# A change to a kernel

A Trainium2 kernel in raw Bass. Each change is traced through the code before it is run; then its result is given, and at the end why.

## The inputs

From the reference program:

~~~python
kernel_name = 'mk_gnn_resnorm_d2_gnn_r64_b82a0f'
~~~

The reference program's inputs, by name, type and shape:

~~~text
x: float32 [100000, 64]
src: int32 [25000]
dst: int32 [25000]
edge_type_50: int32 [25000]
L0_gnn_W1: float32 [64, 64]
L0_gnn_b1: float32 [64]
L0_gnn_W2: float32 [64, 64]
L0_gnn_b2: float32 [64]
L0_gnn_gamma: float32 [64]
L0_gnn_beta: float32 [64]
L0_gnn_eps: float32 [1]
L1_gnn_w0_rel: float32 [50, 4, 16, 16]
L1_gnn_w0_root: float32 [64, 64]
L1_gnn_b0: float32 [64]
L1_gnn_w1_rel: float32 [50, 4, 16, 16]
L1_gnn_w1_root: float32 [64, 64]
L1_gnn_b1: float32 [64]
L1_gnn_w2_rel: float32 [50, 64, 64]
L1_gnn_w2_root: float32 [64, 64]
L1_gnn_b2: float32 [64]
~~~

## The kernel

This version passes the check below. Parts that the changes do not touch are left out, as marked.

~~~python
import numpy as np
import concourse.bass as bass
from concourse import mybir
from contextlib import ExitStack
F32 = mybir.dt.float32
BF16 = mybir.dt.bfloat16
I32 = mybir.dt.int32
ALU = mybir.AluOpType
ACT = mybir.ActivationFunctionType
AX = mybir.AxisListType
N, E, D, R = 100000, 25000, 64, 50
L = 3
P = 128
T = 8
TE = -(-E // (P * T)) * T
EP = P * TE
PE_FULL = E // TE
GE = TE // T
TS = -(-(E // P + R) // T) * T
NS = P * TS
# ... lines 21 to 26 left out
W = T * D
REC = 4
WD = D + REC
BIG = 1 << 23
BINS = 10
DIGIT = 5
RADIX = 1 << DIGIT
PASSES = -(-(N - 1).bit_length() // DIGIT)
# ... lines 35 to 40 stand in the diff
def pairs(n):
    return [list(range(i, min(i + 2, n))) for i in range(0, n, 2)]
SLOT_STEPS = pairs(GS)
SUM_STEPS = pairs(GE)
STEPS = len(SLOT_STEPS) + len(SUM_STEPS)
MIXED = L * STEPS
# ... lines 47 to 53 left out
def norm_round(stage, i, us):
    return i * width(stage) + us[0][0] if stage in ("mix", "fin") else i
def norm_cols(us):
    return slice(us[0][0] * T, us[0][0] * T + T * len(us))
# ... lines 58 to 61 left out
        self.sem, self.base = {}, {}
# ... lines 63 to 68 left out
    def at(self, name, stage, count):
        return self.base[name, stage] + count
def rounds(eng, n, u, body, last=P):
# ... lines 72 to 78 left out
def build(nc, x, src, dst, etype, W1, b1, W2, b2, gamma, beta, eps, w0_rel, w0_root, b0, w1_rel,
          w1_root, c1, w2_rel, w2_root, c2, out):
    ctx = ExitStack()
    with ctx:
        def sb(name, shape, dt=F32):
            return ctx.enter_context(nc.sbuf_tensor(name, shape, dt))
        def dram(name, shape, dt=F32):
            return nc.dram_tensor(name, shape, dt, kind="Internal").ap()
        def sem(name):
            return ctx.enter_context(nc.semaphore(name))
        src_x = dram("src_x", (EP, D))
        dst_x = dram("dst_x", (EP, D))
        dst_rows = [dram(f"dst_rows{l}", (EP, D)) for l in range(L)]
# ... lines 92 to 94 left out
        node_table = dram("node_table", (N, 1))
        edge_rec = dram("edge_rec", (E, 4), I32)
# ... lines 97 to 103 stand in the diff
        pick3 = sb("pick3", [P, P], BF16)
        fold = sb("fold", [P, D])
# ... lines 106 to 108 left out
        edge1 = sb("edge1", [P, TE])
# ... lines 110 to 115 left out
        root = [sb(f"root{l}", [P, P]) for l in range(L)]
# ... lines 117 to 119 left out
        bias3 = [sb(f"bias3_{k}", [P, W], BF16) for k in range(L + 1)]
# ... lines 121 to 132 left out
        last = sb("last", [P, TE])
        openk = sb("openk", [P, TE])
        slotf = sb("slotf", [P, TE])
# ... lines 136 to 152 left out
        relt = sb("relt", [HALF, 2])
# ... lines 154 to 156 left out
        endT = sb("endT", [D, P])
        carT = sb("carT", [D, P + 1])
        carry = sb("carry", [P, D])
# ... lines 160 to 162 left out
        vr = [sb(f"vr{u}", [P, W]) for u in range(U)]
        orow = [sb(f"orow{u}", [P, W]) for u in range(U)]
        ybn = sb("ybn", [P, GD * 6])
        mom = sb("mom", [P, 2, D])
        sums = sb("sums", [P, 12])
        st = sb("st", [P, U * T, 6])
        lns = sb("lns", [P, 6, U * T])
        lnb = sb("lnb", [P, U * T])
        st2 = sb("st2", [P, U * T, 6])
        lns2 = sb("lns2", [P, 6, U * T])
        lnb2 = sb("lnb2", [P, U * T])
# ... lines 174 to 179 left out
        ring_s = [sb(f"ring_s{h}", [P, W]) for h in range(2)]
        ring_d = [sb(f"ring_d{h}", [P, W]) for h in range(2)]
# ... lines 182 to 188 stand in the diff
        inv = sb("inv", [P, TS])
# ... lines 190 to 192 left out
        bank = [ctx.enter_context(nc.psum_tensor(f"bank{k}", [P, 512], F32)) for k in range(8)]
# ... lines 194 to 204 left out
        slots_t = [(aT[2], xT[2]), (aT[3], xT[3])]
        part = [vr[2], vr[3]]
        def edge_rows(a, g, n=1):
            return a.rearrange("(p t) d -> p (t d)", p=P)[:, bass.ds(g * W, W)]
# ... lines 209 to 213 left out
        def slot_view(l, g):
            return slot_rows[l].rearrange("(p t) w -> p t w", p=P)[:, g * T:(g + 1) * T, 0:D]
# ... lines 216 to 264 left out
        S, at = SG.sem, SG.at
# ... lines 266 to 275 left out
        s_wts = sem("weights_loaded")
# ... lines 277 to 292 left out
        s_key = sem("keys_moved")
        s_std = sem("y_std")
        slot_loaded = [sem(f"slot_loaded{h}") for h in range(RING)]
        fetched = [sem(f"fetched{h}") for h in range(RING)]
        s_turned, s_copied = sem("slots_turned"), sem("slots_copied")
        msg_sums, msg_ready = sem("msg_sums"), sem("msg_ready")
# ... lines 299 to 316 stand in the diff
            return d // 2, [(d % 2, P)]
# ... lines 318 to 320 left out
        def _(dve):
            steps = [0]
            def step(ins, name=None):
                steps[0] += 1
                ins.then_inc(s_dve, 1)
                dve.wait_ge(s_dve, steps[0])
                if name:
                    DV[name] = steps[0]
            tt, ts, stt, scan = dve.tensor_tensor, dve.tensor_scalar, dve.scalar_tensor_tensor, dve.tensor_tensor_scan
# ... lines 330 to 378 left out
                dve.tensor_copy(edge_s[0:n, :, 3], dsti[0:n, :]).then_inc(s_q["step"], 1)
# ... lines 380 to 406 left out
                dve.tensor_copy(reli[0:n, :], edge_s[0:n, :, 2]).then_inc(s_q["step"], 1)
# ... lines 408 to 430 left out
            step(stt(off[:, :], off[:, :], float(P), cross[:, :], ALU.mult, ALU.add))
            step(stt(off[:, :], off[:, :], -1.0, excl[:, :], ALU.add, ALU.subtract))
# ... lines 433 to 445 stand in the diff
            ts(long_open[:, :], bank[2][0:1, P:P + 1], 1.0, None, ALU.min)
# ... lines 447 to 471 left out
            def segment_sum(use):
                dve.wait_ge(S["agg_loaded"], at("agg_loaded", use, 16))
                with dve.Fori(0, D // 4) as i:
                    for k in range(4):
# ... lines 476 to 490 stand in the diff
                        for k in range(4):
                            col = aggv[:, :, bass.ds(i * 4 + k, 1)].rearrange("p t o -> p (t o)")
                            stt(col, openk[:, :], carry[:, bass.ds(i * 4 + k, 1)], col, ALU.mult, ALU.add).then_inc(S["carried"], 1)
                with dve.If(flag < 1):
                    short = orow[2][:, 0:SHORT * D].rearrange("p (t d) -> p t d", d=D)
                    tt(short, openk[:, 0:SHORT].unsqueeze(2).to_broadcast([P, SHORT, D]),
                       carry[:, :].unsqueeze(1).to_broadcast([P, SHORT, D]), ALU.mult).then_inc(S["carried"], 1)
                    dve.wait_ge(S["carried"], at("carried", use, 1))
                    tt(aggv[:, 0:SHORT, :], aggv[:, 0:SHORT, :], short, ALU.add).then_inc(S["carried"], 1)
                    dve.sem_inc(S["carried"], D - 2)
                dve.wait_ge(S["carried"], at("carried", use, D))
# ... lines 502 to 516 left out
                    dve.tensor_copy(xT[2 * b + 1][:, :], bank[4 * b + 2][:, :]).then_inc(s_e["copied"], 1)
# ... lines 518 to 556 left out
            for h in range(2):
# ... lines 558 to 564 stand in the diff
                    for j in range(T):
                        ins = dve.bn_stats(stats_[0:p, u * T + j, :], buf[u][0:p, j * D:(j + 1) * D])
                    ins.then_inc(S[seen], 1)
                c = lambda k: at(inner, stage, r * 4 + k)
                dve.wait_ge(S[seen], nth(seen, stage, i, us[-1][0]))
                me, m2e, mo, m2o = (stats_[:, q, k] for k in (1, 2, 4, 5))
                tt(small[:, 0, q], me, mo, ALU.add)
                tt(small[:, 1, q], me, mo, ALU.subtract)
                tt(small[:, 2, q], m2e, m2o, ALU.add).then_inc(S[inner], 1)
                dve.wait_ge(S[inner], c(1))
# ... lines 575 to 580 stand in the diff
                stt(nb[:, q], small[:, 0, q], -0.5, small[:, 5, q], ALU.mult, ALU.mult).then_inc(S[inner], 1)
                dve.wait_ge(S[inner], c(4))
                for u, p in us:
                    for j in range(T):
                        k = u * T + j
                        ins = ts(buf[u][0:p, j * D:(j + 1) * D], buf[u][0:p, j * D:(j + 1) * D], small[0:p, 5, k:k + 1],
                                 nb[0:p, k:k + 1], ALU.mult, ALU.add)
                    ins.then_inc(S[final], 1)
            LN1 = ("v_stats", "ln_step", "var_ready", "std_ready", "x1_ready")
            LN2 = ("v2_stats", "ln2_step", "var2_ready", "std2_ready", "out_ready")
            def sum_x(stage, i, us):
                for u, p in us:
                    if stage in FIRST:
                        dve.wait_ge(S["v2_ready"], free("v2_ready", stage, i, u))
                    else:
                        dve.wait_ge(S[f"stored{u}"], at(f"stored{u}", stage, 16 * (i + 1)))
                    dve.wait_ge(S["y_ready"], nth("y_ready", stage, i, u))
                    stt(vr[u][0:p, :], bank[2 * u][0:p, :], 0.0, xr[u][0:p, :], ALU.max, ALU.add).then_inc(S["v_ready"], 1)
                dve.wait_ge(S["v_ready"], nth_after_free("v_ready", stage, i, us[-1][0]))
# ... lines 600 to 603 left out
            def x1d(i, us):
                for u, p in us:
# ... lines 606 to 608 left out
                    stt(orow[u][:, :], xr[u][:, :], eps1[:, 0:1], agg_group(g), ALU.mult, ALU.add).then_inc(S["x0_ready"], 1)
# ... lines 610 to 613 left out
                dve.wait_ge(S[f"stored{u}"], at(f"stored{u}", "x1d", 16 + 16 * uses("x1d", u)))
# ... lines 615 to 621 stand in the diff
                    dve.wait_ge(S[sm], at(sm, stage, 16 * (i + 1)))
# ... lines 623 to 628 stand in the diff
                dense_out("dense", i, us)
            rounds(dve, DENSE_ONLY, U, dense, last=REST)
# ... lines 631 to 667 left out
            step(ins)
# ... lines 669 to 689 stand in the diff
                    row = slice(t * D, (t + 1) * D)
                    n = a * T + t
                    if t or g:
                        prev = sums[:, (t - 1) * D:t * D] if t else part[(a - 1) % 2][:, (T - 1) * D:T * D]
                        dve.wait_ge(joined, n)
                        ins = stt(sums[:, row], prev, keep[:, g * T + t:g * T + t + 1], rows[:, row], ALU.mult, ALU.add)
                    else:
# ... lines 697 to 733 stand in the diff
                    dve.wait_ge(S[f"scattered{u}"], at(f"scattered{u}", "fin", 16 + 16 * T * i))
                    dve.wait_ge(S[f"x1_loaded{u}"], at(f"x1_loaded{u}", "fin", 16 * (i + 1)))
                    tt(vr[u][:, :], agg[:, g * W:(g + 1) * W], aT[u][:, :], ALU.add).then_inc(S["v_final"], 1)
# ... lines 737 to 740 left out
        def _(sp):
# ... lines 742 to 767 left out
            for h in range(2):
                q = slice(h * D, (h + 1) * D)
                for tile, w in ((w1, W1), (w2, W2), (root[0], w0_root), (root[1], w1_root), (root[2], w2_root)):
                    sp.dma_start(tile[q, q], w[:, :]).then_inc(s_wts, 16)
                for tile, b in ((b1c, b1), (rootb[0], b0), (rootb[1], c1), (rootb[2], c2)):
                    sp.dma_start(tile[q, :], b.rearrange("(d o) -> d o", o=1)).then_inc(s_wts, 16)
# ... lines 774 to 787 stand in the diff
            with sp.Fori(0, GS) as g:
# ... lines 789 to 871 left out
            def load_slots(l, j):
                n = slot_no_of(l, j)
                if n >= RING:
                    sp.wait_ge(s_turned, n - RING + 1)
                if l:
                    m = slot_no_of(l - 1, j)
                    sp.wait_ge(base_out[m % 2], 16 * nth_use(m, 2))
# ... lines 879 to 885 stand in the diff
                    i, us = dense_at(d)
                    load_nodes("mix", i, us)
            def store_dense(d):
                if d >= 0:
                    i, us = dense_at(d)
# ... lines 891 to 896 stand in the diff
            sp.wait_ge(S["v_ready"], at("v_ready", "mix", U))
            load_dense(0)
            sp.wait_ge(s_dve, DV["slots_ready"])
            sp.dma_start(agg[:, :], dst_rows[0].rearrange("(p t) d -> p (t d)", p=P)).then_inc(dst_in, 16)
# ... lines 901 to 927 stand in the diff
                for u, _ in us:
                    if i:
                        sp.wait_ge(S["v_final"], at("v_final", "fin", U + (i - 1) * U + u + 1))
                    sp.dma_start(aT[u][:, :], edge_rows(dst_rows[0], i * U + u)).then_inc(S[f"x1_loaded{u}"], 16)
            rounds(sp, GE, U, load_x1)
        @block.gpsimd
        def _(pool):
# ... lines 935 to 938 left out
            for t_, v_ in ((srci, 0), (dsti, N), (reli, R), (dprev, -1)):
                pool.memset(t_[:, :], v_)
# ... lines 941 to 946 stand in the diff
            pool.iota(bins[:, :], [[1, R]], base=0, channel_multiplier=0, allow_small_or_imprecise_dtypes=True)
# ... lines 948 to 973 left out
                        pool.tensor_copy(ring_q[0:PE_FULL, :, :], edge_s[0:PE_FULL, bass.ds(g * T, T), :]).then_inc(s_q["copied"], 1)
# ... lines 975 to 1072 left out
            for u in range(U):
                pool.wait_ge(S[f"stored{u}"], at(f"stored{u}", "x1d", 16 + 16 * per_buffer(GE, U, u)))
# ... lines 1075 to 1080 stand in the diff
                    pool.wait_ge(slot_loaded[b], 16 * nth_use(n, RING))
                    for k in range(T):
                        pool.indirect_dma_start(
                            out=wide_flat[b][:, k * D:(k + 1) * D], out_offset=None, in_=dst_rows[l][:, :],
                            in_offset=bass.IndirectOffsetOnAxis(ap=lidx[:, j * T + k:j * T + k + 1], axis=0),
                            bounds_check=EP - 1, oob_is_err=False).then_inc(fetched[b], 16)
                for h in range(2):
                    pool.wait_ge(msg_out[h], 16 * per_buffer(slot_no_of(l + 1, 0), 2, h))
                for g in range(GE):
# ... lines 1090 to 1093 left out
                    for k in range(T):
                        pool.indirect_dma_start(
                            out=gath[b][:, k * D:(k + 1) * D], out_offset=None, in_=msg_rows[:, :],
                            in_offset=bass.IndirectOffsetOnAxis(ap=addr_i[:, g * T + k:g * T + k + 1], axis=0),
# ... lines 1098 to 1116 left out
        def _(act):
# ... lines 1118 to 1172 left out
            def dense(i, us):
# ... lines 1174 to 1179 left out
                for u, p in us:
                    act.wait_ge(S["out_ready"], nth("out_ready", "dense", i, u))
                    act.dma_start(node_rows(out, FIRST["dense"] + i * U + u, p), orow[u][0:p, :]).then_inc(S[f"stored{u}"], 16)
# ... lines 1183 to 1212 stand in the diff
                    u = us[0][0]
                    act.wait_ge(S["r0_ready"], nth("r0_ready", "mix", i, u))
                    act.activation(aT[u][:, :], bank[2 * u][:, :], ACT.Relu, bias=rootb[0][:, 0:1]).then_inc(S["r0_relu"], 1)
            def r1_relu(d):
                if d >= 0:
                    i, us = dense_at(d)
                    u = us[0][0]
                    act.wait_ge(S["r1_ready"], nth("r1_ready", "mix", i, u))
                    act.activation(xT[u][:, :], bank[2 * u + 1][:, :], ACT.Relu, bias=rootb[1][:, 0:1]).then_inc(S["r1_relu"], 1)
            def second_copy(d):
                if d >= 0:
                    copy_x1("mix", *dense_at(d))
            def second_std(d):
                if d >= 0:
                    root_std("mix", "var2_ready", "std2_ready", *dense_at(d), 1)
# ... lines 1228 to 1272 stand in the diff
            rounds(act, GE, U, final)
        @block.tensor
        def _(pe):
            mm = pe.matmul
            pe.sem_inc(S["x_turned"], U)
            step = [0]
            def done(ins):
# ... lines 1280 to 1296 left out
            pe.wait_ge(s_dve, DV["tile_rel"])
# ... lines 1298 to 1303 left out
            def turn(dest, rows, p):
                for j in range(4):
                    ins = pe.transpose(dest[:, j * p:(j + 1) * p], rows[0:p, j * P:(j + 1) * P], ident[0:p, 0:p])
                return ins
# ... lines 1308 to 1325 left out
            def rows_out(dest, lhs, w, bias, p):
                if bias is not None:
                    mm(dest[0:p, :], pick3[:, 0:p], bias[:, :], start=True, stop=False, skip_group_check=True)
                for j in range(4):
                    ins = mm(dest[0:p, j * P:(j + 1) * P], lhs[:, j * p:(j + 1) * p], w[:, :], start=bias is None,
                             stop=True, skip_group_check=True)
                return ins
            def stats(i, us):
                turn_x("stats", i, us)
                hidden("stats", i, us)
                for u, p in us:
                    pe.wait_ge(S["hid_relu"], at("hid_relu", "stats", i * U + u + 1))
# ... lines 1338 to 1350 stand in the diff
                    g = i * 2 + b
# ... lines 1352 to 1354 left out
                    turn(bank[4 * b + 2], xr[2 * b + 1], P).then_inc(s_e["turned"], 1)
# ... lines 1356 to 1434 left out
            def turn_slots(l, j):
# ... lines 1436 to 1485 stand in the diff
            def second_root(root_k, d):
# ... lines 1487 to 1536 stand in the diff
def kernel(**inputs):
# ... lines 1538 to 1549 left out
~~~

## The check

Each version is built for the chip and then run in the instruction-level simulator with its race detector on. The run must end, and the outputs must be finite and agree with the reference within bounds. A version can fail by a data race, a semaphore race, a deadlock, NaN or inf, wrong values, a read of memory that it has not written, or a refusal by the build. The simulator fills memory that was never written with NaN and refuses most reads of bytes that still belong to an earlier tile.

## Change 1, to the kernel above

~~~diff
--- before.py
+++ after.py
@@ -35,6 +35,8 @@
 HALF = TS // 2
 EPS = 1e-5
 SHORT = T
+HT = T // 2
+HW = HT * D
 SORTING = 3
 FASTER = 2 * SORTING
 RING = 4
@@ -97,7 +99,7 @@
         key_line = dram("key_line", (NS + 1,))
         agg = sb("agg", [P, TE * D])
         aggv = agg[:, :].rearrange("p (t d) -> p t d", d=D)
-        rel_w = sb("rel_w", [D, L * R * D])
+        rel_w = sb("rel_w", [D + 1, R * 2 * D])
         ident = sb("ident", [P, P])
         before = sb("before", [P, P])
         ones = sb("ones", [P, P])
@@ -182,7 +184,10 @@
         wide_flat = [sb(f"wide{h}", [P, T * WD]) for h in range(RING)]
         wide = [w[:, :].rearrange("p (t w) -> p t w", w=WD) for w in wide_flat]
         gath = [sb(f"gath{h}", [P, W]) for h in range(RING)]
-        dst_t = sb("dst_t", [P, W])
+        dst_t = [sb(f"dst_t{h}", [P, W]) for h in range(2)]
+        opened = sb("opened", [P, D])
+        open_f = sb("open_f", [P, 2])
+        open_pos = sb("open_pos", [P, 1], I32)
         idx_a = [sb(f"idx_a{h}", [P, T], I32) for h in range(U)]
         idx_b = [sb(f"idx_b{h}", [P, T], I32) for h in range(2)]
         val = [sb(f"val{h}", [P, T]) for h in range(U)]
@@ -299,18 +304,22 @@
         msg_out = [sem(f"msg_out{h}") for h in range(2)]
         base_ready, base_relu = sem("base_ready"), sem("base_relu")
         base_out = [sem(f"base_out{h}") for h in range(2)]
-        pre_turned, pre_copied, pre_rows, pre_done = (sem("pre_" + k) for k in ("turned", "copied", "rows", "done"))
+        pre_turned, pre_copied, pre_rows = (sem("pre_" + k) for k in ("turned", "copied", "rows"))
+        next_w = sem("next_weights")
+        open_got, open_fixed, open_put = sem("open_got"), sem("open_fixed"), sem("open_put")
         got = [sem(f"msgs_got{h}") for h in range(RING)]
         joined, added = sem("rows_joined"), sem("chunk_added")
         dst_in, dst_out = sem("dst_rows_in"), sem("dst_rows_out")
-        relu_v, relu_a = sem("dst_relu_vector"), sem("dst_relu_scalar")
         RADIX_STEPS = 2 + 2 * RADIX // 8 + 3 + 1 + 6 + 5 * RADIX // 8 - 1 + 2
         DV = {}
-        WTS = 16 * 34
+        WTS = 16 * 31
+        NEXT_W = (0, 6, 7)
         def slot_no_of(l, j):
             return l * GS + j
         def chunk_of(l, g):
             return l * GE + g
+        def dst_bank(g, k):
+            return bank[4 + 2 * (g % 2) + k]
         def nth_use(n, ring):
             return n // ring + 1
         def dense_at(d):
@@ -433,13 +442,18 @@
             for h in range(2):
                 step(ts(relge[:, :], tend[0:HALF, :], tile_no[:, h:h + 1], None, ALU.is_le))
                 step(dve.tensor_reduce(relt[:, h:h + 1], relge[:, :], AX.X, ALU.add))
-            step(ts(relt[:, :], relt[:, :], float(R - 1), float(D), ALU.min, ALU.mult), "tile_rel")
+            step(ts(relt[:, :], relt[:, :], float(R - 1), float(2 * D), ALU.min, ALU.mult), "tile_rel")
             place(step, relf, R, BINS)
             step(ts(tmpf[:, :], relf[:, :], float(R), float(BIG), ALU.is_ge, ALU.mult))
             step(tt(hi_i[:, :], slotf[:, :], tmpf[:, :], ALU.add))
             step(ts(lo_i[:, :], hi_i[:, :], P - 1, None, ALU.bitwise_and))
             step(ts(hi_i[:, :], hi_i[:, :], 7, None, ALU.logical_shift_right))
             step(stt(addr_i[:, :], lo_i[:, :], float(TS), hi_i[:, :], ALU.mult, ALU.add))
+            step(tt(slotf[:, :], last[:, :], openk[:, :], ALU.mult))
+            step(tt(slotf[:, :], slotf[:, :], edge1[:, :], ALU.mult))
+            step(dve.tensor_reduce(open_f[:, 0:1], slotf[:, :], AX.X, ALU.add))
+            step(ts(open_f[:, 1:2], open_f[:, 0:1], 0.0, float(BIG), ALU.is_equal, ALU.mult))
+            step(stt(open_pos[:, :], open_f[:, 0:1], -1.0, open_f[:, 1:2], ALU.add, ALU.add))
             dve.wait_ge(s_pe, 4)
             dve.tensor_copy(akT[:, :], bank[2][0:D, 0:P])
             dve.memset(carT[:, 0:1], 0.0)
@@ -476,15 +490,17 @@
                         col = aggv[:, :, bass.ds(i * 4 + k, 1)].rearrange("p t o -> p (t o)")
                         scan(col, keep[:, :], col, 0.0, ALU.mult, ALU.add).then_inc(S["scanned"], 1)
                 dve.wait_ge(S["scanned"], at("scanned", use, D))
-                carry_over(use)
-            def carry_over(use):
+                carry_rows(use, 4)
+                add_carry(use)
+            def carry_rows(use, turn):
                 dve.wait_ge(S["end_turned"], at("end_turned", use, 1))
-                dve.tensor_copy(endT[:, :], bank[4][0:D, 0:P]).then_inc(S["carry_step"], 1)
+                dve.tensor_copy(endT[:, :], bank[turn][0:D, 0:P]).then_inc(S["carry_step"], 1)
                 dve.wait_ge(S["carry_step"], at("carry_step", use, 1))
                 scan(carT[:, 1:P + 1], akT[:, :], endT[:, :], 0.0, ALU.mult, ALU.add).then_inc(S["carry_step"], 1)
                 dve.wait_ge(S["carry_turned"], at("carry_turned", use, 1))
-                dve.tensor_copy(carry[:, :], bank[5][:, 0:D]).then_inc(S["carry_step"], 1)
+                dve.tensor_copy(carry[:, :], bank[turn + 1][:, 0:D]).then_inc(S["carry_step"], 1)
                 dve.wait_ge(S["carry_step"], at("carry_step", use, 3))
+            def add_carry(use):
                 flag = dve.value_load(long_open[0:1, 0:1], min_val=0, max_val=1)
                 with dve.If(flag > 0):
                     with dve.Fori(0, D // 4) as i:
@@ -558,7 +574,10 @@
                 q = slice(h * D, (h + 1) * D)
                 ins = stt(w2n[:, q], w2[:, q], 0.5, mom[:, 1, :], ALU.mult, ALU.mult)
             step(ins, "w2n")
-            def layer_norm(stage, i, us, buf, stats_, small, nb, names):
+            def layer_norm(*a):
+                norm_stats(*a)
+                norm_rows(*a)
+            def norm_stats(stage, i, us, buf, stats_, small, nb, names):
                 seen, inner, var, std, final = names
                 q, r = norm_cols(us), norm_round(stage, i, us)
                 for u, p in us:
@@ -575,6 +594,10 @@
                 stt(small[:, 1, q], small[:, 1, q], D / 4.0, small[:, 1, q], ALU.mult, ALU.mult).then_inc(S[inner], 1)
                 dve.wait_ge(S[inner], c(2))
                 tt(small[:, 3, q], small[:, 1, q], small[:, 2, q], ALU.add).then_inc(S[var], 1)
+            def norm_rows(stage, i, us, buf, stats_, small, nb, names):
+                seen, inner, var, std, final = names
+                q, r = norm_cols(us), norm_round(stage, i, us)
+                c = lambda k: at(inner, stage, r * 4 + k)
                 dve.wait_ge(S[std], at(std, stage, r + 1))
                 dve.reciprocal(small[:, 5, q], small[:, 4, q]).then_inc(S[inner], 1)
                 dve.wait_ge(S[inner], c(3))
@@ -615,7 +638,7 @@
             def dense_x1(stage, i, us):
                 sum_x(stage, i, us)
                 layer_norm(stage, i, us, vr, st, lns, lnb, LN1)
-            def dense_out(stage, i, us):
+            def dense_sum(stage, i, us):
                 for u, p in us:
                     sm = f"stored{u}" if stage == "dense" else f"out_stored{u}"
                     dve.wait_ge(S["r2_ready"], nth("r2_ready", stage, i, u))
@@ -623,6 +646,8 @@
                     dve.wait_ge(S["x1_ready"], nth("x1_ready", stage, i, u))
                     tt(orow[u][0:p, :], bank[2 * u][0:p, :], vr[u][0:p, :], ALU.add).then_inc(S["v2_ready"], 1)
                 dve.wait_ge(S["v2_ready"], nth_after_free("v2_ready", stage, i, us[-1][0]))
+            def dense_out(stage, i, us):
+                dense_sum(stage, i, us)
                 layer_norm(stage, i, us, orow, st2, lns2, lnb2, LN2)
             def dense(i, us):
                 dense_x1("dense", i, us)
@@ -669,21 +694,25 @@
             step(tt(runX, runX, runS, ALU.subtract))
             step(dve.reciprocal(runX, runX), "run_inv")
             dve.wait_ge(s_pe, 9)
+            for pair in slots_t:
+                for t_ in pair:
+                    dve.memset(t_[D:D + 1, :], 1.0)
             step(dve.tensor_copy(inv[:, :], bank[4][:, 0:TS]), "slots_ready")
             for u in range(2):
                 dve.wait_ge(S[f"stored{u}"], at(f"stored{u}", "dense", 16 + 16 * uses("dense", u)))
             def mean(l, j):
                 n = slot_no_of(l, j)
-                h = n % 2
-                dve.wait_ge(msg_sums, n + 1)
-                if n >= 2:
-                    dve.wait_ge(msg_out[h], 16 * nth_use(n - 2, 2))
-                tt(ring_d[h][:, :].rearrange("p (t d) -> p t d", d=D),
-                   bank[6][:, :].rearrange("p (t d) -> p t d", d=D),
-                   inv[:, j * T:(j + 1) * T].unsqueeze(2).to_broadcast([P, T, D]), ALU.mult).then_inc(msg_ready, 1)
+                for h in range(2):
+                    dve.wait_ge(msg_sums, 2 * n + h + 1)
+                    if n >= 2 and not h:
+                        dve.wait_ge(msg_out[n % 2], 16 * nth_use(n - 2, 2))
+                    tt(ring_d[n % 2][:, h * HW:(h + 1) * HW].rearrange("p (t d) -> p t d", d=D),
+                       bank[6 + h][:, :].rearrange("p (t w) -> p t w", w=2 * D)[:, :, 0:D],
+                       inv[:, j * T + h * HT:j * T + (h + 1) * HT].unsqueeze(2).to_broadcast([P, HT, D]),
+                       ALU.mult).then_inc(msg_ready, 1)
             def sum_chunk(l, g):
                 a = chunk_of(l, g)
-                b, cols = a % RING, slice(g * T, (g + 1) * T)
+                b = a % RING
                 rows, sums = gath[b], part[a % 2]
                 dve.wait_ge(got[b], 16 * T * nth_use(a, RING))
                 for t in range(T):
@@ -697,37 +726,54 @@
                         ins = dve.tensor_copy(sums[:, row], rows[:, row])
                     ins.then_inc(joined, 1)
                 dve.wait_ge(joined, (a + 1) * T)
-                dve.wait_ge(pre_done, a + 1)
-                tt(agg[:, g * W:(g + 1) * W], agg[:, g * W:(g + 1) * W], sums[:, :], ALU.add).then_inc(added, 1)
-            def first_dense(d):
+                dve.wait_ge(pre_rows, a + 1)
+                tt(agg[:, g * W:(g + 1) * W], dst_bank(g, 1)[:, :], sums[:, :], ALU.add).then_inc(added, 1)
+            def first_sum(d):
                 i, us = dense_at(d)
-                dense_x1("mix", i, us)
-            def second_dense(d):
+                sum_x("mix", i, us)
+                norm_stats("mix", i, us, vr, st, lns, lnb, LN1)
+            def first_rows(d):
+                i, us = dense_at(d)
+                norm_rows("mix", i, us, vr, st, lns, lnb, LN1)
+            def second_sum(d):
                 if d >= 0:
                     i, us = dense_at(d)
-                    dense_out("mix", i, us)
+                    dense_sum("mix", i, us)
+                    norm_stats("mix", i, us, orow, st2, lns2, lnb2, LN2)
+            def second_rows(d):
+                if d >= 0:
+                    i, us = dense_at(d)
+                    norm_rows("mix", i, us, orow, st2, lns2, lnb2, LN2)
             for l in range(L):
                 for s, group in enumerate(SLOT_STEPS):
                     d = l * STEPS + s
+                    second_rows(d - 2)
                     mean(l, group[0])
-                    first_dense(d)
+                    first_sum(d)
                     if len(group) > 1:
                         mean(l, group[1])
-                    second_dense(d - 1)
+                    first_rows(d)
+                    second_sum(d - 1)
                 for s, group in enumerate(SUM_STEPS):
                     d = l * STEPS + len(SLOT_STEPS) + s
+                    second_rows(d - 2)
                     sum_chunk(l, group[0])
-                    first_dense(d)
+                    if len(group) == 1:
+                        carry_rows(f"m{l}", 6)
+                        if l < L - 1:
+                            dve.wait_ge(open_got, 16 * (l + 1))
+                            tt(opened[:, :], opened[:, :], carry[:, :], ALU.add).then_inc(open_fixed, 1)
+                    first_sum(d)
                     if len(group) > 1:
                         sum_chunk(l, group[1])
-                    second_dense(d - 1)
-                if l == L - 1:
-                    second_dense(MIXED - 1)
-                dve.wait_ge(added, chunk_of(l, GE))
-                carry_over(f"m{l}")
+                    first_rows(d)
+                    second_sum(d - 1)
                 if l < L - 1:
-                    for g in range(0, GE, 2):
-                        ts(agg[:, g * W:(g + 1) * W], agg[:, g * W:(g + 1) * W], 0.0, None, ALU.max).then_inc(relu_v, 1)
+                    dve.wait_ge(dst_out, 16 * GE * (l + 1))
+                add_carry(f"m{l}")
+            second_rows(MIXED - 2)
+            second_sum(MIXED - 1)
+            second_rows(MIXED - 1)
             def final(i, us):
                 for u, p in us:
                     g = i * U + u
@@ -774,14 +820,17 @@
             for k, b in enumerate((b2, gamma, beta, b0, c1, c2)):
                 sp.dma_start(row_v[:, k, :], b.partition_broadcast(P)).then_inc(s_wts, 16)
             sp.dma_start(eps1[:, :], eps.partition_broadcast(P)).then_inc(s_wts, 16)
-            wv = rel_w[:, :].rearrange("d (l r o) -> d l r o", l=L, r=R)
-            nb = w0_rel.shape[1]
-            db = D // nb
-            for l, w in ((0, w0_rel), (1, w1_rel)):
-                for b in range(nb):
-                    q = slice(b * db, (b + 1) * db)
-                    sp.dma_start(wv[q, l, :, q], w[:, b].rearrange("r d o -> d r o")).then_inc(s_wts, 16)
-            sp.dma_start(wv[:, 2], w2_rel.rearrange("r d o -> d r o")).then_inc(s_wts, 16)
+            wv = rel_w[:, :].rearrange("d (r o) -> d r o", r=R)
+            def blocks(w, w_root, b, done):
+                nb = w.shape[1]
+                db = D // nb
+                for k in range(nb):
+                    q = slice(k * db, (k + 1) * db)
+                    sp.dma_start(wv[q, :, q], w[:, k].rearrange("r d o -> d r o")).then_inc(done, 16)
+                sp.dma_start(wv[0:D, :, D:2 * D], w_root[:, :].unsqueeze(1).to_broadcast([D, R, D])).then_inc(done, 16)
+                sp.dma_start(wv[D:D + 1, :, D:2 * D],
+                             b.rearrange("(o d) -> o d", o=1).unsqueeze(1).to_broadcast([1, R, D])).then_inc(done, 16)
+            blocks(w0_rel, w0_root, b0, s_wts)
             sp.wait_ge(s_fill, 2)
             sp.dma_start(node_table.rearrange("(p t) o -> p (t o)", p=PE_FULL), zeros[0:PE_FULL, :]).then_inc(s_zero, 16)
             sp.dma_start(key_line[0:1].rearrange("(p o) -> p o", p=1), zeros[0:1, 0:1]).then_inc(s_zero, 16)
@@ -879,7 +928,7 @@
                 sp.dma_start(slot_tile(n % RING), slot_view(l, j)).then_inc(slot_loaded[n % RING], 16)
             def store_messages(l, j):
                 n = slot_no_of(l, j)
-                sp.wait_ge(msg_ready, n + 1)
+                sp.wait_ge(msg_ready, 2 * n + 2)
                 sp.dma_start(edge_rows(msg_rows, j), ring_d[n % 2][:, :]).then_inc(msg_out[n % 2], 16)
             def load_dense(d):
                 if d < MIXED:
@@ -891,6 +940,10 @@
                     u = us[0][0]
                     sp.wait_ge(S["out_ready"], nth("out_ready", "mix", i, u))
                     sp.dma_start(node_rows(out, d, P), orow[u][:, :]).then_inc(S[f"out_stored{u}"], 16)
+            def store_chunk(l, g):
+                if l < L - 1:
+                    sp.wait_ge(added, chunk_of(l, g) + 1)
+                    sp.dma_start(edge_rows(dst_rows[l + 1], g), agg[:, g * W:(g + 1) * W]).then_inc(dst_out, 16)
             for j in range(RING):
                 load_slots(0, j)
             shift_keys()
@@ -901,27 +954,29 @@
             for l in range(L):
                 for s, group in enumerate(SLOT_STEPS):
                     d = l * STEPS + s
-                    load_dense(d + 1)
-                    store_dense(d - 2)
                     for j in group:
                         if j + RING < GS:
                             load_slots(l, j + RING)
+                        if j == group[0]:
+                            load_dense(d + 1)
+                            store_dense(d - 3)
                         store_messages(l, j)
                 for s, group in enumerate(SUM_STEPS):
                     d = l * STEPS + len(SLOT_STEPS) + s
+                    if s == 0:
+                        sp.wait_ge(msg_sums, 2 * slot_no_of(l + 1, 0))
+                        if l == 0:
+                            blocks(w1_rel, w1_root, c1, next_w)
+                        elif l == 1:
+                            sp.dma_start(wv[0:D, :, 0:D], w2_rel.rearrange("r d o -> d r o")).then_inc(next_w, 16)
                     load_dense(d + 1)
-                    store_dense(d - 2)
+                    store_dense(d - 3)
                     if s == 1 and l < L - 1:
                         for j in range(RING):
                             load_slots(l + 1, j)
-                if l < L - 1:
-                    for g in range(GE):
-                        if g % 2:
-                            sp.wait_ge(relu_a, l * (GE // 2) + g // 2 + 1)
-                        else:
-                            sp.wait_ge(relu_v, l * (GE - GE // 2) + g // 2 + 1)
-                        sp.dma_start(edge_rows(dst_rows[l + 1], g), agg[:, g * W:(g + 1) * W]).then_inc(dst_out, 16)
-            sp.wait_ge(msg_sums, slot_no_of(L, 0))
+                    for g in group:
+                        store_chunk(l, g)
+            store_dense(MIXED - 3)
             store_dense(MIXED - 2)
             store_dense(MIXED - 1)
             def load_x1(i, us):
@@ -941,6 +996,7 @@
             pool.memset(dnext[:, :], N).then_inc(s_fill, 1)
             for b in range(RING):
                 pool.memset(gath[b][:, :], 0.0)
+            pool.memset(opened[:, :], 0.0)
             pool.memset(zeros[:, :], 0.0).then_inc(s_fill, 1)
             for k, sm in enumerate(s_tab + s_ws + [S[f"scattered{u}"] for u in range(U)]):
                 pool.dma_start(primer[:, k:k + 1], eps.rearrange("(p o) -> p o", p=1)).then_inc(sm, 16)
@@ -1075,6 +1131,15 @@
             for l in range(L):
                 if l:
                     pool.wait_ge(dst_out, 16 * GE * l)
+                    pool.indirect_dma_start(
+                        out=opened[:, :], out_offset=None, in_=dst_rows[l][:, :],
+                        in_offset=bass.IndirectOffsetOnAxis(ap=open_pos[:, 0:1], axis=0),
+                        bounds_check=EP - 1, oob_is_err=False).then_inc(open_got, 16)
+                    pool.wait_ge(open_fixed, l)
+                    pool.indirect_dma_start(
+                        out=dst_rows[l][:, :], out_offset=bass.IndirectOffsetOnAxis(ap=open_pos[:, 0:1], axis=0),
+                        in_=opened[:, :], in_offset=None, bounds_check=EP - 1, oob_is_err=False).then_inc(open_put, 16)
+                    pool.wait_ge(open_put, 16 * l)
                 for j in range(GS):
                     n = slot_no_of(l, j)
                     b = n % RING
@@ -1183,30 +1248,32 @@
             rounds(act, DENSE_ONLY, U, dense, last=REST)
             def copy_slots(l, j):
                 n = slot_no_of(l, j)
+                f = ACT.Relu if l else ACT.Copy
                 act.wait_ge(s_turned, n + 1)
-                act.activation(slots_t[n % 2][0][0:D, :], bank[4][0:D, :], ACT.Copy)
-                act.activation(slots_t[n % 2][1][0:D, :], bank[4][D:P, :], ACT.Copy).then_inc(s_copied, 1)
+                if n >= 2:
+                    act.wait_ge(msg_sums, 2 * (n - 1))
+                act.activation(slots_t[n % 2][0][0:D, :], bank[4 + n % 2][0:D, :], f)
+                act.activation(slots_t[n % 2][1][0:D, :], bank[4 + n % 2][D:P, :], f).then_inc(s_copied, 1)
             def next_rows(l, j):
                 if l == L - 1:
                     return
                 n = slot_no_of(l, j)
-                h = n % 2
-                act.wait_ge(base_ready, n + 1)
-                if n >= 2:
-                    act.wait_ge(base_out[h], 16 * nth_use(n - 2, 2))
-                act.activation(ring_s[h][:, :], bank[7][:, :], ACT.Relu).then_inc(base_relu, 1)
-                act.wait_ge(base_relu, n + 1)
-                act.dma_start(slot_view(l + 1, j), ring_s[h][:, :].rearrange("p (t d) -> p t d", d=D)).then_inc(base_out[h], 16)
+                b = n % 2
+                for h in range(2):
+                    act.wait_ge(msg_sums, 2 * n + h + 1)
+                    if n >= 2 and not h:
+                        act.wait_ge(base_out[b], 16 * nth_use(n - 2, 2))
+                    act.activation(ring_s[b][:, h * HW:(h + 1) * HW].rearrange("p (t d) -> p t d", d=D),
+                                   bank[6 + h][:, :].rearrange("p (t w) -> p t w", w=2 * D)[:, :, D:2 * D],
+                                   ACT.Relu).then_inc(base_relu, 1)
+                act.wait_ge(base_relu, 2 * n + 2)
+                act.dma_start(slot_view(l + 1, j), ring_s[b][:, :].rearrange("p (t d) -> p t d", d=D)).then_inc(base_out[b], 16)
             def copy_dst(l, g):
                 a = chunk_of(l, g)
                 act.wait_ge(pre_turned, a + 1)
-                act.activation(dst_t[:, :], bank[5][:, :], ACT.Copy).then_inc(pre_copied, 1)
-            def keep_dst(l, g):
-                a = chunk_of(l, g)
-                act.wait_ge(pre_rows, a + 1)
-                if l:
-                    act.wait_ge(dst_out, 16 * GE * l)
-                act.activation(agg[:, g * W:(g + 1) * W], bank[5][:, :], ACT.Copy).then_inc(pre_done, 1)
+                if a >= 2:
+                    act.wait_ge(pre_rows, a - 1)
+                act.activation(dst_t[a % 2][:, :], dst_bank(g, 0)[:, :], ACT.Relu if l else ACT.Copy).then_inc(pre_copied, 1)
             def r0_relu(d):
                 if d >= 0:
                     i, us = dense_at(d)
@@ -1228,45 +1295,36 @@
             for l in range(L):
                 for s, group in enumerate(SLOT_STEPS):
                     d = l * STEPS + s
-                    own = [g for g in group if g < GE]
+                    copy_slots(l, group[0])
                     copy_x("mix", *dense_at(d))
+                    second_std(d - 2)
                     second_copy(d - 1)
-                    copy_slots(l, group[0])
-                    if own:
-                        copy_dst(l, own[0])
                     relu_hidden("mix", *dense_at(d), eps1[:, 0:1])
                     r0_relu(d - 1)
                     next_rows(l, group[0])
-                    if own:
-                        keep_dst(l, own[0])
+                    if len(group) > 1:
+                        copy_slots(l, group[1])
                     r1_relu(d - 1)
                     root_std("mix", "var_ready", "std_ready", *dense_at(d), 0)
                     if len(group) > 1:
-                        copy_slots(l, group[1])
-                        if len(own) > 1:
-                            copy_dst(l, own[1])
                         next_rows(l, group[1])
-                        if len(own) > 1:
-                            keep_dst(l, own[1])
-                    second_std(d - 1)
                 for s, group in enumerate(SUM_STEPS):
                     d = l * STEPS + len(SLOT_STEPS) + s
+                    copy_dst(l, group[0])
                     copy_x("mix", *dense_at(d))
+                    second_std(d - 2)
                     second_copy(d - 1)
                     relu_hidden("mix", *dense_at(d), eps1[:, 0:1])
                     r0_relu(d - 1)
+                    if len(group) > 1:
+                        copy_dst(l, group[1])
                     r1_relu(d - 1)
                     root_std("mix", "var_ready", "std_ready", *dense_at(d), 0)
-                    second_std(d - 1)
-                if l == L - 1:
-                    second_copy(MIXED - 1)
-                    r0_relu(MIXED - 1)
-                    r1_relu(MIXED - 1)
-                    second_std(MIXED - 1)
-                else:
-                    act.wait_ge(S["carried"], at("carried", f"m{l}", D))
-                    for g in range(1, GE, 2):
-                        act.activation(agg[:, g * W:(g + 1) * W], agg[:, g * W:(g + 1) * W], ACT.Relu).then_inc(relu_a, 1)
+            second_std(MIXED - 2)
+            second_copy(MIXED - 1)
+            r0_relu(MIXED - 1)
+            r1_relu(MIXED - 1)
+            second_std(MIXED - 1)
             def final(i, us):
                 for u, p in us:
                     root_std("fin", "var_ready", "std_ready", i, [(u, p)], 1)
@@ -1338,13 +1396,13 @@
                     mm(bank[2 * u][:, 0:4 * p], w2[:, :], aT[u][:, 0:4 * p], start=True, stop=True).then_inc(S["y_ready"], 1)
             rounds(pe, GD, U, stats, last=REST)
             pe.wait_ge(S["y_counted"], at("y_counted", "stats", GD + U))
-            def carry_turns(use, end):
-                pe.transpose(bank[4][0:D, 0:P], end, ident[:, :]).then_inc(S["end_turned"], 1)
+            def carry_turns(use, end, b):
+                pe.transpose(bank[b][0:D, 0:P], end, ident[:, :]).then_inc(S["end_turned"], 1)
                 pe.wait_ge(S["carry_step"], at("carry_step", use, 2))
-                pe.transpose(bank[5][:, 0:D], carT[:, 0:P], ident[0:D, 0:D]).then_inc(S["carry_turned"], 1)
+                pe.transpose(bank[b + 1][:, 0:D], carT[:, 0:P], ident[0:D, 0:D]).then_inc(S["carry_turned"], 1)
                 pe.wait_ge(S["carry_step"], at("carry_step", use, 3))
             pe.wait_ge(S["scanned"], at("scanned", "neigh", D))
-            carry_turns("neigh", agg[:, (TE - 1) * D:TE * D])
+            carry_turns("neigh", agg[:, (TE - 1) * D:TE * D], 4)
             pe.sem_inc(s_e["turned"], 2)
             def edge_change(i, us):
                 for b, _ in us:
@@ -1436,50 +1494,47 @@
                 n = slot_no_of(l, j)
                 b = n % RING
                 pe.wait_ge(fetched[b], 16 * T * nth_use(n, RING))
-                if n:
-                    pe.wait_ge(s_copied, n)
+                if n >= 2:
+                    pe.wait_ge(s_copied, n - 1)
+                if l and j < 2:
+                    pe.wait_ge(added, chunk_of(l, 0))
                 for k in range(0, T, 2):
-                    ins = pe.transpose(bank[4][:, k * D:(k + 2) * D], wide_flat[b][:, k * D:(k + 2) * D], ident[:, :])
+                    ins = pe.transpose(bank[4 + n % 2][:, k * D:(k + 2) * D], wide_flat[b][:, k * D:(k + 2) * D], ident[:, :])
                 ins.then_inc(s_turned, 1)
             def weight_columns(j):
                 return [pe.value_load(rel_tab[0:1, j * T + k:j * T + k + 1]) for k in range(T)]
-            def slot_lhs(n, k):
-                return slots_t[n % 2][k % 2][0:D, (k // 2) * P:(k // 2 + 1) * P]
-            def messages(l, j, w_at):
+            def slot_products(l, j, w_at):
                 n = slot_no_of(l, j)
                 pe.wait_ge(s_copied, n + 1)
-                if n:
-                    pe.wait_ge(msg_ready, n)
-                for k in range(T):
-                    ins = mm(bank[6][:, k * D:(k + 1) * D], slot_lhs(n, k),
-                             rel_w[:, bass.ds(w_at[k] + l * R * D, D)], start=True, stop=True)
-                ins.then_inc(msg_sums, 1)
-            def next_rows(l, j):
-                if l == L - 1:
-                    return
-                n = slot_no_of(l, j)
-                if n:
-                    pe.wait_ge(base_relu, n)
-                mm(bank[7][:, :], pick3[:, :], bias3[1 + l][:, :], start=True, stop=False, skip_group_check=True)
-                for k in range(T):
-                    ins = mm(bank[7][:, k * D:(k + 1) * D], slot_lhs(n, k), root[l][0:D, 0:D], start=False, stop=True,
-                             skip_group_check=True)
-                ins.then_inc(base_ready, 1)
+                for h in range(2):
+                    if n:
+                        pe.wait_ge(msg_ready, 2 * n - 1 + h)
+                        if l < L - 1 or j == 0:
+                            pe.wait_ge(base_relu, 2 * n - 1 + h)
+                    for k in range(h * HT, (h + 1) * HT):
+                        ins = mm(bank[6 + h][:, (k % HT) * 2 * D:(k % HT + 1) * 2 * D],
+                                 slots_t[n % 2][k % 2][0:D + 1, (k // 2) * P:(k // 2 + 1) * P],
+                                 rel_w[0:D + 1, bass.ds(w_at[k], 2 * D)], start=True, stop=True)
+                    ins.then_inc(msg_sums, 1)
             def turn_dst(l, g):
                 a = chunk_of(l, g)
                 if l == 0:
                     pe.wait_ge(dst_in, 16)
-                elif g % 2:
-                    pe.wait_ge(relu_a, (l - 1) * (GE // 2) + g // 2 + 1)
                 else:
-                    pe.wait_ge(relu_v, (l - 1) * (GE - GE // 2) + g // 2 + 1)
-                if a:
-                    pe.wait_ge(pre_done, a)
-                turn(bank[5], agg[:, g * W:(g + 1) * W], P).then_inc(pre_turned, 1)
+                    pe.wait_ge(S["carried"], at("carried", f"m{l - 1}", D))
+                if g < 2:
+                    pe.wait_ge(s_copied, slot_no_of(l + 1, 0))
+                    pe.wait_ge(msg_ready, 2 * slot_no_of(l + 1, 0))
+                    pe.wait_ge(base_relu, 2 * slot_no_of(min(l + 1, L - 1), 0))
+                else:
+                    pe.wait_ge(pre_copied, a - 1)
+                turn(dst_bank(g, 0), agg[:, g * W:(g + 1) * W], P).then_inc(pre_turned, 1)
             def dst_root(l, g):
                 a = chunk_of(l, g)
                 pe.wait_ge(pre_copied, a + 1)
-                rows_out(bank[5], dst_t, root[l], bias3[1 + l], P).then_inc(pre_rows, 1)
+                if g >= 2:
+                    pe.wait_ge(added, a - 1)
+                rows_out(dst_bank(g, 1), dst_t[a % 2], root[l], bias3[1 + l], P).then_inc(pre_rows, 1)
             def second_turn(d):
                 if d >= 0:
                     turn_x1("mix", *dense_at(d))
@@ -1487,50 +1542,46 @@
                 if d >= 0:
                     root_k("mix", *dense_at(d))
             for l in range(L):
+                if l:
+                    pe.wait_ge(next_w, 16 * NEXT_W[l])
                 for s, group in enumerate(SLOT_STEPS):
                     d = l * STEPS + s
-                    own = [g for g in group if g < GE]
                     w_at = weight_columns(group[0])
+                    turn_slots(l, group[0])
                     turn_x("mix", *dense_at(d))
                     second_turn(d - 1)
-                    turn_slots(l, group[0])
-                    if own:
-                        turn_dst(l, own[0])
+                    slot_products(l, group[0], w_at)
                     hidden("mix", *dense_at(d))
                     second_root(root_0, d - 1)
-                    messages(l, group[0], w_at)
-                    next_rows(l, group[0])
-                    if own:
-                        dst_root(l, own[0])
+                    if len(group) > 1:
+                        w_at = weight_columns(group[1])
+                        turn_slots(l, group[1])
                     dense_y("mix", *dense_at(d))
                     second_root(root_1, d - 1)
                     if len(group) > 1:
-                        w_at = weight_columns(group[1])
-                        turn_slots(l, group[1])
-                        if len(own) > 1:
-                            turn_dst(l, own[1])
+                        slot_products(l, group[1], w_at)
                     second_root(root_2, d - 1)
-                    if len(group) > 1:
-                        messages(l, group[1], w_at)
-                        next_rows(l, group[1])
-                        if len(own) > 1:
-                            dst_root(l, own[1])
                 for s, group in enumerate(SUM_STEPS):
                     d = l * STEPS + len(SLOT_STEPS) + s
+                    turn_dst(l, group[0])
                     turn_x("mix", *dense_at(d))
                     second_turn(d - 1)
+                    dst_root(l, group[0])
                     hidden("mix", *dense_at(d))
                     second_root(root_0, d - 1)
+                    if len(group) > 1:
+                        turn_dst(l, group[1])
                     dense_y("mix", *dense_at(d))
                     second_root(root_1, d - 1)
+                    if len(group) > 1:
+                        dst_root(l, group[1])
                     second_root(root_2, d - 1)
-                if l == L - 1:
-                    second_turn(MIXED - 1)
-                    second_root(root_0, MIXED - 1)
-                    second_root(root_1, MIXED - 1)
-                    second_root(root_2, MIXED - 1)
-                pe.wait_ge(joined, chunk_of(l, GE) * T)
-                carry_turns(f"m{l}", part[(chunk_of(l, GE) - 1) % 2][:, (T - 1) * D:T * D])
+                pe.wait_ge(joined, chunk_of(l + 1, 0) * T)
+                carry_turns(f"m{l}", part[(chunk_of(l, GE) - 1) % 2][:, (T - 1) * D:T * D], 6)
+            second_turn(MIXED - 1)
+            second_root(root_0, MIXED - 1)
+            second_root(root_1, MIXED - 1)
+            second_root(root_2, MIXED - 1)
 _INS = ['x', 'src', 'dst', 'edge_type_50', 'L0_gnn_W1', 'L0_gnn_b1', 'L0_gnn_W2', 'L0_gnn_b2', 'L0_gnn_gamma',
         'L0_gnn_beta', 'L0_gnn_eps', 'L1_gnn_w0_rel', 'L1_gnn_w0_root', 'L1_gnn_b0', 'L1_gnn_w1_rel',
         'L1_gnn_w1_root', 'L1_gnn_b1', 'L1_gnn_w2_rel', 'L1_gnn_w2_root', 'L1_gnn_b2']
~~~

### Trace

1. The hunks in order.
- Constants: `HT=4`, `HW=256`.
- `rel_w` goes from [64, 9600] to [65, 6400]. `dst_t` is doubled. `opened`, `open_f` and `open_pos` are new.
- Semaphores: `pre_done`, `relu_v`, `relu_a` go; `next_w`, `open_got`, `open_fixed`, `open_put` come. `WTS` becomes 16*31.
- Relation offsets scale by 2D. `open_pos` is computed from `last`, `openk`, `edge1`.
- The carry is split into `carry_rows` and `add_carry`, the norm into stats and rows.
- Row D of `slots_t` becomes 1.0. `mean` works in halves from banks 6 and 7, and `sum_chunk` adds from `dst_bank`.
- SP: weight reload per layer, stores at d-3, `store_chunk`. Pool: repair of open rows.
- ACT and PE: slots alternate banks 4/5, products fill 6/7, and dst work moves to the sum steps.

2. Sizes: TE=200, GE=25, TS=248, GS=31. There are 16 slot steps, 13 sum steps, STEPS=29, MIXED=87. `rel_w` shrinks by 12800 bytes per partition, while `dst_t` adds 2048 and `opened` 256, so space falls.

3. Weight counts. The old relation loads number nb+nb+1, the new nb+2. The drop 34 to 31 gives nb=4, and `NEXT_W` = 6 agrees with nb+2; layer 2 adds one, 7. The greatest offset is 49*128=6272, and 6272+128=6400 fits. Is `rel_w` overwritten while read? SP waits `msg_sums` 2*31*(l+1) before reloading, and PE waits `next_w` 96, then 112. Closed. The fill of the off-diagonal blocks is in left-out lines; a fill of all rows over the former two-block width is also 6400 columns.

4. Row 64 of the stationary tiles. `dve.memset(t_[D:D+1, :], 1.0)` starts at partition 64 and precedes the `slots_ready` step on the same engine. Mix dense work uses u=0,1 only, so aT/xT 2 and 3 are free, and `copy_slots` writes only 0:D. K=65 in both operands is consistent. PE's own wait for `slots_ready` lies in left-out lines, but bank 4 needed that order already.

5. Slot banks. Turn n writes bank 4+n%2 after `s_copied` n-1, so slot n-2 has been copied. The copy of n waits `msg_sums` 2(n-1), so the products of n-2 have read `slots_t[n%2]`. Products of n wait `msg_ready` and `base_relu` at 2n-1+h. For n=1, h=0 that is 1; for n=62 (l=2, j=0) it is 123 and 124, and ACT produces 124 in all. Later slots of layer 2 skip `base_relu` properly, as ACT reads nothing there.

6. Do ACT and DVE touch bank 6+h together? `mean` and `next_rows` both wait `msg_sums` 2n+h+1. They read disjoint columns, 0:D and D:2D of each 2D group, of the same bank. The Trainium skill's page "PSUM — Partial Sum Buffer" says that on the chip even read against read of one bank and quadrant collides. Neither access changes bytes, so it is no ordinary race; whether the check's detector counts two reads is not shown. This stays a real risk.

7. Dst banks. Chunk g uses 4/5 when even, 6/7 when odd. For g<2, PE waits for all slot copies, means and base relus: for l=0 the values are 31, 62, 62; for l=2 they are 93, 186, 124. For g>=2 `pre_copied` a-1 and `added` a-1 free the banks of a-2. `dst_t[a%2]` is guarded by `pre_rows` a-1. The next layer's slots 0 and 1 wait `added` 25l. Closed.

8. The agg values. PE reads chunk g of the previous layer before DVE overwrites it, since DVE waits `pre_rows` a+1. Relu is now applied on the copy, and again on slot copies for l>0, where base rows are already non-negative. For l>0 PE waits `carried`, so it sees carried sums. The last layer's agg has no relu, as before.

9. Rows stored before the carry. `dst_rows[l+1]` lacks the carry. Which rows are later gathered? The segment ends. At most one open segment ends in a partition, and `open_pos` picks edge1-1, or BIG-1=8388607 when none, beyond EP-1. Pool gathers after `dst_out`, DVE adds `carry`, Pool scatters, waits `open_put`, and only then fetches. `slotf` is overwritten after its use in `addr_i`; any later reader, and where `openk` is made, is left out. `long_open` comes from a PE result taken right after, which suggests `openk` exists.

10. Does the repair deadlock? In the last sum step (l=0, d=28) DVE does chunk 24, then `carry_rows` waits PE. PE must first finish the dense work of 28 and the roots of 27. Turning x of 28 needs the second sum of 26, done in step 27; `second_turn(27)` needs rows of 27, done in step 27. ACT reaches `r1_relu(27)` before `root_std` of 28, which is the one that needs DVE. So PE arrives at `carry_turns`. `open_got` needs 25 stores; SP issues store 24 after `added` 25, already made. Pool has no msg gather left. Closed.

11. Carry banks: m layers use 6/7 on both sides, neigh uses 4/5 on both. Bank 7 was last read for chunk 23, before DVE's last `joined`. `add_carry` waits `dst_out` 400(l+1) before changing agg under a store.

12. Dense pipeline. `dense_sum(d)` runs in DVE step d+1 and waits the store of d-2. SP issues `store_dense(d-2)` in step d+1, ahead of its waits for messages or chunks of that step, and `out_ready` of d-2 came in DVE step d. ln2 counts run stats(d-1), rows(d-1), stats(d), so r*4+k holds. The tail runs rows 85, sum 86, rows 86. SP's tail stores 84, 85, 86.

13. Removed `sp.wait_ge(msg_sums, slot_no_of(L, 0))`: does `load_x1` hit aT[2] early? SP waited 186 at l=2, s=0. Closed. ACT's layer-end waits on `carried` go with its agg writes.

14. Semaphore reuse: `base_out` and `msg_out` have one DMA in flight each; `dst_out` is waited only at full totals. The halves in `mean` have shape [P,4,64] on all operands.

15. Weighing: the riskiest new access is the scatter into `dst_rows[l]`, closed by `pool.wait_ge(open_put, 16 * l)`. The open item is two readers of banks 6/7, followed by left-out users of `slotf`. No certain fault was met, so a pass is forecast.

Verdict before the run: it passes the check (chance of passing: 71 in 100).

### Result

The version failed with a data race.

~~~text
PsumBankConflict: PSUM bank conflict (core 0): Activation READ(bank6) and the earlier DVE READ(bank6) both use PSUM bank 6, partitions 0-31, and nothing orders them: the earlier instruction is DVE instruction #2036 and engine Activation is only synchronized with DVE instructions through #2035.
Prior Instruction I-3232 : DVE TensorTensor wait:S[msg_sums]>=1 out=[dt.float32@ring_d0_set:[[512, 128], [1, 256]]] in=[dt.float32@bank6_set:[[512, 128], [128, 4], [1, 64]], dt.float32@inv_set:[[248, 128], [1, 4], [0, 64]]] op=AluOpType.mult  update:S[msg_ready]++1
Current Instruction I-23164 : ACT Activation wait:S[msg_sums]>=1 out=[dt.float32@ring_s0_set:[[512, 128], [1, 256]]] in=[dt.float32@bank6_set+64:[[512, 128], [128, 4], [1, 64]], 0, 1, 0] func=ActivationFunctionType.Relu  update:S[base_relu]++1
~~~

## Trying a fix

Step 6 found it. I-3232 is `mean`'s DVE read and I-23164 the Relu of ACT's `next_rows`; both start from `msg_sums` >= 1 on bank 6, partitions 0-31. ACT must instead await DVE's `msg_ready`, which every layer supplies and which already follows the products.

~~~diff
--- before.py
+++ after.py
@@ -1261,5 +1261,5 @@
                 b = n % 2
                 for h in range(2):
-                    act.wait_ge(msg_sums, 2 * n + h + 1)
+                    act.wait_ge(msg_ready, 2 * n + h + 1)
                     if n >= 2 and not h:
                         act.wait_ge(base_out[b], 16 * nth_use(n - 2, 2))
~~~

`msg_ready` reaches 2n+h+1 only when `mean` has read that half, so both banks 6 and 7 are read in turn, after the products. The new wait closes no cycle: ACT has already run `copy_slots` and `second_std(d - 2)`, and before the second slot also `root_std` of d. No space or count changes. A second fault in left-out lines, or in the later weight reload and repair of open rows, is the remaining risk. Chance of passing: 77 in 100.

The patched version passed the check.

The pass confirms that ordering the two readers removes the reported conflict; the patched version was not run on a chip. The patch cures the fault and keeps the shared banks, giving up the overlap of the two reads of one half. "ACT must instead await" is too strong: `mean` could wait for `base_relu` instead, though only before the last layer, where `next_rows` returns early.

## Why change 1 failed

Two engines may not use one PSUM bank in the same 32-partition quadrant unordered, even for two reads; the check applies this rule. Before the change separate banks protected these lines: `mean` read `bank[6]` and `next_rows` read `bank[7]`.

A chip would be harmed wherever the two reads overlap in time: the PSUM page in step 6 reports measured ScalarE-read against VectorE-read collisions, with an error status and mostly wrong read data.

The trace in hindsight. Step 6 found the exact pair and cited the rule, then kept it only as a risk: "Neither access changes bytes, so it is no ordinary race; whether the check's detector counts two reads is not shown." It left open that a read pair might be exempt, although the cited page says that reads against reads are included. Step 15 then said "No certain fault was met", although the two waits were identical and nothing in either reader ordered it after the other.

The recounted waits in steps 5 and 7 hold: 1 for slot 1, 123 and 124 for slot 62, and 186 and 124 before layer 2's chunks. They order PE's rewrites against the readers, not the readers against each other. The worry about later users of `slotf` in step 15 did not stop the patched version, which has the same lines.

To carry over. When a change packs two results into one PSUM bank and different engines drain them from the same 32-partition quadrant, check that a wait, direct or through another engine, orders the two readers: a shared wait on the producer leaves them free to collide, even on disjoint columns.
